# A change to a kernel

A Trainium2 kernel in raw Bass. Each change is traced through the code before it is run; then its result is given, and at the end why.

## The inputs

The reference program's inputs, by name, type and shape:

~~~text
x: float32 [3125, 256]
src: int32 [50000]
dst: int32 [50000]
edge_attr_2: float32 [50000, 2]
L0_gnn_W_forward: float32 [64, 256]
L0_gnn_W_reverse: float32 [64, 256]
L0_gnn_attn_forward: float32 [1, 4, 64]
L0_mix_Wq: float32 [4, 256, 256]
L0_mix_Wk: float32 [4, 256, 256]
L0_mix_Wv: float32 [4, 256, 256]
L0_mix_Wo: float32 [4, 256, 256]
L0_mix_bo: float32 [4, 256]
L0_mix_ln1_g: float32 [4, 256]
L0_mix_ln1_b: float32 [4, 256]
L0_mix_W1: float32 [4, 256, 1024]
L0_mix_b1: float32 [4, 1024]
L0_mix_W2: float32 [4, 1024, 256]
L0_mix_b2: float32 [4, 256]
L0_mix_ln2_g: float32 [4, 256]
L0_mix_ln2_b: float32 [4, 256]
L0_ffn_gate_w: float32 [256, 8]
L0_ffn_gate_b: float32 [8]
L0_ffn_W1: float32 [8, 256, 512]
L0_ffn_b1: float32 [8, 512]
L0_ffn_W2: float32 [8, 512, 256]
L0_ffn_b2: float32 [8, 256]
L1_gnn_weight: float32 [512, 256]
L1_gnn_bias: float32 [256]
L1_mix_w_qkv: float32 [256, 768]
L1_mix_b_qkv: float32 [768]
L1_mix_kln_g: float32 [32]
L1_mix_kln_b: float32 [32]
L1_mix_vln_g: float32 [32]
L1_mix_vln_b: float32 [32]
L1_mix_w1: float32 [256, 256]
L1_mix_b1: float32 [256]
L1_mix_w2: float32 [256, 256]
L1_mix_b2: float32 [256]
L1_ffn_Wr: float32 [256, 8]
L1_ffn_br: float32 [8]
L1_ffn_W1: float32 [8, 256, 256]
L1_ffn_b1: float32 [8, 256]
L1_ffn_g1: float32 [8, 256]
L1_ffn_be1: float32 [8, 256]
L1_ffn_m1: float32 [8, 256]
L1_ffn_v1: float32 [8, 256]
L1_ffn_W2: float32 [8, 256, 256]
L1_ffn_b2: float32 [8, 256]
L1_ffn_g2: float32 [8, 256]
L1_ffn_be2: float32 [8, 256]
L1_ffn_m2: float32 [8, 256]
L1_ffn_v2: float32 [8, 256]
L1_ffn_Wo: float32 [8, 256, 256]
L1_ffn_bo: float32 [8, 256]
~~~

## The kernel

This version passes the check below. Parts that the changes do not touch are left out, as marked.

~~~python
from contextlib import ExitStack, contextmanager
import concourse.bass as bass
from concourse import mybir
F32 = mybir.dt.float32
R32 = mybir.dt.float32r
I32 = mybir.dt.int32
ALU = mybir.AluOpType
ACT = mybir.ActivationFunctionType
AX = mybir.AxisListType
P = 128
D = 256
H = D // P
N = 3125
TP = 125
NT = N // TP
GT = 5
NG = NT // GT
TS = TP + 1
E = 50000
CH = 128
NCH = 400
RW = 100
RR = NCH // RW
CG = 10
NCG = NCH // CG
GC = CG // 2
PR = CG // 2
NPR = NCH // 2
W = 48
WS = 128
NW = 25
NP = NW * WS
MH = 4
MF = 64
TW = 2 * MF + 2 * MH
# ... lines 36 to 52 left out
def loop(engine, count, *tallies):
    start = [(t.base, t.n) for t, _ in tallies]
    with engine.Fori(0, count) as i:
        for (t, per), (b, n) in zip(tallies, start):
            t.base, t.n = i * per + (b + n), 0
        yield i
        for t, per in tallies:
            assert t.n == per, (t.n, per)
    for (t, per), (b, n) in zip(tallies, start):
        t.base, t.n = b, n + count * per
NL = 4
AH = 8
AD = D // AH
FF = 4 * D
FT = FF // P
NE = 8
MT = 4
SUB = ((0, 3), (3, 2))
A_SCALE = float(AD) ** -0.25
MW = MF + MH
KW = D + 1
# ... lines 74 to 79 stand in the diff
UB = 2
NU = NCH // UC
T_MOE = NT
TURN_LAG = 8
ACT_GO = 2 + MH
T_L1 = T_MOE + NT
T_FFN1 = T_L1 + NT
F_LAYER = 2 * FT * NG
F_MOE = NL * F_LAYER
NUN = 32
UT = 2 * P
F_RET = F_MOE + NUN * MT
F_FFN1 = F_RET + NG * 2 * 4
Y_MOE = NT
Y_EXP = Y_MOE + NT
Q_MOE = NG
Q_ROWS = Q_MOE
Q_L1 = Q_ROWS + NG
Q_FFN1 = Q_L1
# ... lines 99 to 119 left out
def build(nc, ctx, a, out):
    def sem(name):
        return ctx.enter_context(nc.semaphore(name))
    def sb(name, shape, dt=F32, scope=ctx):
        return scope.enter_context(nc.sbuf_tensor(name, shape, dt))
# ... lines 125 to 130 left out
    spill = dram("spill", (NCG, P, CG * MW))
# ... lines 132 to 136 left out
    z = sb("z", [TP, NT, D])
    srcT = sb("srcT", [P, NCH + 2 * CG], I32)
    relT = sb("relT", [P, NCH + UC])
    restT = sb("restT", [P, NCH])
    base_i = sb("base_i", [1, NPR], I32)
    posT = sb("posT", [P, NCH])
    slot_i = sb("slot_i", [1, RW], I32)
    side = sb("side", [TP, 2, RW])
    rest_i = sb("rest_i", [1, 1], I32)
    dinv = sb("dinv", [TP, NT])
    lng = sb("lng", [P, NL, 2, H])
    lnb = sb("lnb", [P, NL, 2, H])
    b1c = sb("b1c", [P, NL, FT])
    b1s = sb("b1s", [P, NL, FT])
    st6 = sb("st6", [TP, GT, 6])
    mv = sb("mv", [TP, GT, 2])
    ve = sb("ve", [TP, GT])
    sd = sb("sd", [TP, GT])
    rstd = sb("rstd", [TP, GT])
    m12 = sb("m12", [TP, 2, NT])
# ... lines 157 to 162 stand in the diff
    s0a = ExitStack()
    bnraw = sb("bnraw", [2 * 5 * NE, D], F32, s0a)
    bnp = sb("bnp", [P, 2, 5, NE * H], F32, s0a)
    bnh = sb("bnh", [P, 2, NE * H], F32, s0a)
    ohs1 = sb("ohs1", [P, WS], R32, s0a)
    iow1 = sb("iow1", [P, WS], F32, s0a)
    s0a.close()
    g1 = sb("g1", [TP, G_RING, D], F32, s0)
    g_sq = sb("g_sq", [TP, D], F32, s0)
    w_bn = sb("w_bn", [TP, NT, 6], F32, s0)
    w_mv = sb("w_mv", [TP, NT, 2], F32, s0)
    ss, ssr, w_ve, w_nm, w_rs, w_nr = [sb(k, [TP, NT], F32, s0) for k in ("ss", "ssr", "w_ve", "w_nm", "w_rs", "w_nr")]
    w_half = sb("w_half", [TP, 1], F32, s0)
    s0.close()
    hT = [sb(f"hT{k}", [P, H, GT, TS], R32) for k in range(2)]
    gf = sb("gf", [P, 2, 3 * TS])
    s0 = ExitStack()
    qT = sb("qT", [P, H, D], F32, s0)
    s0.close()
# ... lines 182 to 195 left out
    pa = ctx.enter_context(nc.psum_tensor("pa", [P, 3, 512], F32))
    pb = ctx.enter_context(nc.psum_tensor("pb", [P, 2, 512], F32))
# ... lines 198 to 203 left out
    m1 = sb("m1", [P, GC, MW], F32, sg)
    m2 = sb("m2", [P, 2, GC, MW], F32, sg)
# ... lines 206 to 223 left out
    wfr = sb("wfr", [MF, 2, D], F32, s1)
    att = sb("att", [MH, MF], F32, s1)
    attT = sb("attT", [MF, MH], F32, s1)
    wcf = sb("wcf", [P, H, TW], F32, s1)
    wcat = [sb(f"wcat{k}", [P, H, TW], R32, s1) for k in range(2)]
    s1_low = sb("s1_low", [P, 7264], F32, s1)
    trow = sb("trow", [TP, NT, TW], F32, s1)
    x_bn = sb("x_bn", [TP, NT, 6], F32, s1)
    x_mv = sb("x_mv", [TP, NT, 2], F32, s1)
    x_ve = sb("x_ve", [TP, NT], F32, s1)
    x_nm = sb("x_nm", [TP, NT], F32, s1)
    x_rs = sb("x_rs", [TP, NT], F32, s1)
    x_nr = sb("x_nr", [TP, NT], F32, s1)
    x_half = sb("x_half", [TP, GT], F32, s1)
    posf = sb("posf", [RW, RR, CH], F32, s1)
    wrapf = sb("wrapf", [RW, RR, CH], F32, s1)
    row_i = sb("row_i", [P, 1], I32, s1)
    rowf = sb("rowf", [P, 1], F32, s1)
    g_base, g_slot, g_node, g_first, g_end = [sb(k, [RW, 1], F32, s1) for k in ("g_base", "g_slot", "g_node", "g_first", "g_end")]
    g_thr = sb("g_thr", [RW, NT - 1], F32, s1)
    g_cmp = sb("g_cmp", [RW, NT - 1], F32, s1)
    g_diag = sb("g_diag", [RW, RW], F32, s1)
    s1.close()
# ... lines 247 to 253 stand in the diff
    ohs = sb("ohs", [P, WS], F32, s3)
    iow = sb("iow", [P, WS], F32, s3)
    acc = sb("acc", [MF + 1, MH + 1, NP], F32, s3)
    gout = sb("gout", [TP, 2, D], F32, s3)
    den = sb("den", [TP, 2, 2, MH], F32, s3)
    um = sb("um", [TP, TP], F32, s3)
    tri = sb("tri", [P, NE, NE], F32, s3)
    idi = sb("idi", [TP, NT], I32, s3)
    s3.close()
    s5 = ExitStack()
    qs = sb("qs", [TP, NT, D], F32, s5)
    hk = sb("hk", [TP, 2, GT, KW + 1], F32, s5)
    ks = sb("ks", [TP, 2, GT, D], F32, s5)
    rT = [sb(f"rT{k}", [P, H, GT, TS], R32, s5) for k in range(2)]
    nT = [sb(f"nT{k}", [P, H, 3, TS], R32, s5) for k in range(2)]
    s5r = ExitStack()
    wqkr = sb("wqkr", [P, H, 2 * D], F32, s5r)
    s5r.close()
    wqk = [sb(f"wqk{k}", [P, H, 2 * D], R32, s5) for k in (1, 0)][::-1]
# ... lines 273 to 275 left out
    w1 = [sb(f"w1{k}", [P, H, FF], R32, s5) for k in (1, 0)][::-1]
# ... lines 277 to 279 left out
    w2 = [sb(f"w2{k}", [P, FT, D], R32, s5) for k in (1, 0)][::-1]
    mo = [sb(f"mo{k}", [P, H, D], R32, s5) for k in range(2)]
    cs = sb("cs", [P, H, KW], F32, s5)
    cm = sb("cm", [P, H, P], F32, s5)
    bqb = sb("bqb", [TP, D], F32, s5)
    bor = sb("bor", [1, 2, D], F32, s5)
    b2r = sb("b2r", [2, 2, D], F32, s5)
    b2h = sb("b2h", [2, D], R32, s5)
    b2x = sb("b2x", [P, 2, D], R32, s5)
    minus = sb("minus", [P, TP], R32, s5)
    two_rows = sb("two_rows", [P, 1], F32, s5)
    quarter = sb("quarter", [1, P], F32, s5)
    wv = sb("wv", [P, H, D], F32, s5)
    wo = sb("wo", [P, H, D], F32, s5)
    kmx = sb("kmx", [TP, D], F32, s5)
    kmy = sb("kmy", [TP, D], F32, s5)
    kmt = sb("kmt", [P, H], F32, s5)
    kmr = sb("kmr", [P, 2, H], F32, s5)
    kmd = sb("kmd", [P, H], F32, s5)
    corr = sb("corr", [P, H], F32, s5)
# ... lines 300 to 306 stand in the diff
    n_nm, h_nm = [sb(f"{k}_nm", [TP, GT], F32, s5) for k in "nh"]
    n_rs, h_rs = [sb(f"{k}_rs", [TP, GT], F32, s5) for k in "nh"]
    n_nr, h_nr = [sb(f"{k}_nr", [TP, GT], F32, s5) for k in "nh"]
    s5.close()
    s5.close()
    sg.close()
    s6m = ExitStack()
    e1 = sb("e1", [P, 3, H, MT * P], F32, s6m)
    e2 = sb("e2", [P, NE, MT, D], F32, s6m)
    hid = sb("hid", [P, MT, UT], F32, s6m)
    hn2 = sb("hn2", [TP, GT, D], F32, s6m)
    xtT = sb("xtT", [P, 2, H, UT], F32, s6m)
    be6 = sb("be6", [P, NE, D], F32, s6m)
    xtok = sb("xtok", [P, 4, D], F32, s6m)
    yo = sb("yo", [P, 2, D], F32, s6m)
    b1r = sb("b1r", [P, NE, MT], F32, s6m)
    b1u = sb("b1u", [P, NUN, MT], F32, s6m)
    tabi = sb("tabi", [P, 2 * NUN], I32, s6m)
    uei = sb("uei", [1, NUN], I32, s6m)
# ... lines 326 to 414 left out
    wbank = [pa[:, 0], pa[:, 1], pa[:, 2], pb[:, 0], pb[:, 1]]
# ... lines 416 to 459 left out
    def bursts(m):
        k = NGA * UG + 5 * m
        at = k + UG - m % UG
        return (range(k, at), range(at, k + 5)) if m < NMA else (range(0), range(0))
    def chunk_landed(k):
        b = k % (UB * UG)
        return s[f"rw{b}"], (32 * len(range(b, NT, 4)) if b < 4 else past.get(f"rw{b}", 0)) + 16 * (k // (UB * UG) + 1)
    def chunk_used(k):
        n, c = divmod(k, UG)
        return (s["win_ps"], NPR + n + 1) if c == UG - 1 else (s["ch_used"], past["ch_used"] + n * (UG - 1) + c + 1)
    def groups_added(n):
        return NPR + PR + 2 * n
# ... lines 472 to 484 left out
    for n in ("stage x_ld edge_ld w_ld const pool_w dve_w dve_go act_go pe_go "
              "mvr sdr hn_ready t_ps t_hi t_lo y_ps y_used row_st "
              "settle_DVE settle_PE settle_Pool settle_SP settle_Activation gat0 gat1 msg_ready msg_st0 msg_st1 "
              "msg_ld0 msg_ld1 msg_one oh_ready wm_ready ax_ready win_ps win_used "
              "g_ps g_used out_st "
              "up_ps gf_done f_hi f_lo act_used "
              "sm_ld bo_ld b2_ready wq_ld wvo_ld w1_ld w2_ld wq_hi wq_lo bq_go bq_ps bq_ev w1_hi w1_lo b1_ps b1_ready w1b w2_hi w2_lo "
              "n_st n_rs n_ap n_T n_hi n_lo h_st h_rs h_ap h_T h_hi h_lo q_sm q_T q_hi q_lo m_ps m_add "
              "kp_ps k_ev qp_ps q_ev kmax km_T km_red km_d km_go bc_ps k_sub k_corr k_exp q_sub q_exp "
              "t_acc cs_up tn_go tn_T ta_go cx_ps cx_go mo_ps mo_hi mo_lo d_ps d_add "
              "xin_ld p6_ld lg_go ex_go cw_go e_ready "
              "t1_st0 t1_st1 t1_st2 t1_st3 t1_st4 z_ready p7_ld kv_go sq_go kv_ready pe7 dve7 g7 "
              "ra_ld ra_used ra_oh ra_mm ra_w rb_ld rb_in rb_oh rb_mm rb_w rb_sum "
              "cwt cwg_in row_go rw0 rw1 rw2 rw3 rw4 rw7 o1_ready "
              "p9_ld f_ld0 f_ld1 f_split bn_go act9").split():
        s[n] = sem(n)
    past = {}
    for new, old, value in (("e_ld0", "wq_ld", 128), ("e_ld1", "bo_ld", 128), ("e_ld2", "wvo_ld", 128), ("e_ld3", "sm_ld", 320),
                            ("row2_st0", "row_st", 32 * NG + 16), ("row2_st1", "x_ld", 32), ("x_ld1", "p7_ld", 0), ("x_ld2", "p9_ld", 0),
                            ("x_ld3", "f_ld0", 0), ("x_ld4", "f_ld1", 0), ("be6_ld", "w_ld", 48),
# ... lines 505 to 511 stand in the diff
        s[new], past[new] = s[old], value
    block = ctx.enter_context(nc.Block())
    xg = a["x"].rearrange("(g t p) d -> g p t d", g=NG, p=TP)
    og = out.rearrange("(g t p) d -> g p t d", g=NG, p=TP)
    def x_loaded(g):
        return s[f"x_ld{g}"] if g else s["x_ld"]
    def by_rows(dst, src_):
        for rows in (slice(0, 112), slice(112, TP)):
            yield dst[rows], src_[rows]
    def stage_end(eng, n):
        eng.drain().then_inc(s["stage"], 1)
        eng.wait_ge(s["stage"], 5 * n)
    def settle(eng):
        eng.sem_inc(s["settle_" + eng.engine.name], 1)
    def slot_free(t, j):
        return t + (2, 0, 1, 1, 1)[j]
    def hi_lo_products(ps, lhs, rhs, first=True, last=True):
        for n, (l, r) in enumerate(((0, 0), (0, 1), (1, 0))):
            mm = nc.tensor.matmul(ps, lhs(l), rhs(r), start=first and n == 0, stop=last and n == 2)
# ... lines 531 to 538 left out
    def expert_of(values, u):
        return bass.ds(values[u], 1)
# ... lines 541 to 575 left out
    def _(sp):
# ... lines 577 to 586 left out
        def edge_rows(to, flat, first, n, at=0, size=row, k=1):
            sp.dma_start(to[first:first + n, at * k:(at + size) * k],
                         flat[(first * row + at) * k:((first + n - 1) * row + at + size) * k].rearrange("(p e) -> p e", p=n)
                         ).then_inc(s["edge_ld"], 16)
        def pad_rows(to, flat, k=1):
# ... lines 592 to 640 left out
        def up_load(l):
            sp.dma_start(w1r[:, :, :], a["L0_mix_W1"][l].rearrange("(h p) n -> p h n", p=P)).then_inc(s["w1_ld"], 16)
        def down_load(l):
            sp.dma_start(w2r[:, :, :], a["L0_mix_W2"][l].rearrange("(c p) n -> p c n", p=P)).then_inc(s["w2_ld"], 16)
        def store_message(i):
            sp.wait_ge(s["msg_ready"], i + 1)
            sp.dma_start(spill[i // 2][:, i % 2 * GC * MW:(i % 2 + 1) * GC * MW],
                         m2[:, i % 2].rearrange("p c f -> p (c f)")).then_inc(s[f"msg_st{i % 2}"], 16)
        down_load(0)
        for i in range(MSG_HEAD):
            if i + 1 < NL:
                sp.wait_ge(s["b1_ps"], i + 1)
                bias_load(NL - 2 - i)
            store_message(i)
        for k, (l, g) in enumerate(slots):
            if g == 0 and l + 1 < NL:
                sp.wait_ge(s["qp_ps"], 3 * NG * (l + 1))
                sp.wait_ge(s["kp_ps"], 3 * NG * (l + 1))
                sp.wait_ge(s["mo_ps"], l + 1)
                sp.wait_ge(s["b2_ready"], l)
                layer_loads(l + 1)
            for i in range(MSG_SLOT[g]):
                if i == 2 and g == NG - 1 and l + 1 < NL:
                    sp.wait_ge(s["up_ps"], F_LAYER * (l + 1))
                    up_load(l + 1)
                    sp.wait_ge(s["act_used"], F_LAYER * (l + 1) + 4)
                    down_load(l + 1)
                store_message(msg_first[k] + i)
# ... lines 669 to 685 stand in the diff
                sp.wait_ge(s["ra_used"], n + 1)
                sp.dma_start(msg[:, 0].rearrange("p c f -> p (c f)"),
                             spill[bass.ds(n, 1)].rearrange("o p c -> p (o c)")).then_inc(s["ra_ld"], 16)
        stage_end(sp, 3)
        for e in range(NE):
            sp.dma_start(e2[:, e, :, :],
                         a["L0_ffn_W2"][e].rearrange("(c p) n -> p c n", p=P)).then_inc(s[f"e_ld{e // 2}"], 16)
            if e == 0:
                sp.dma_start(be6[:, :, :].rearrange("p e d -> p (e d)"),
                             a["L0_ffn_b2"].rearrange("(o e) d -> o (e d)", o=1).to_broadcast([P, NE * D])).then_inc(s["be6_ld"], 16)
                sp.dma_start(b1r[:, :, :], a["L0_ffn_b1"].rearrange("e (c p) -> p e c", p=P),
                             allow_slow_non_contiguous=True).then_inc(s["be6_ld"], 16)
            if e < NG:
                sp.wait_ge(s["hn_ready"], T_MOE + (e + 1) * GT + 1)
                for to, of in by_rows(table2.rearrange("(g t p) c -> g p t c", g=NG, p=TP)[e], gate_rows(e)[:, :, :]):
                    sp.dma_start(to, of).then_inc(s[f"row2_st{e % 2}"], 16)
        def p9(out_, in_):
            sp.dma_start(out_, in_).then_inc(s["p9_ld"], 16)
        for n in range(2):
# ... lines 705 to 708 left out
        sp.wait_ge(s["tab_go"], past["tab_go"] + 1)
# ... lines 710 to 717 left out
        for u in range(NUN):
            for i in range(2):
                sp.wait_ge(s["yo_go"], past["yo_go"] + 2 * u + i + 1)
# ... lines 721 to 772 left out
    def _(pool):
# ... lines 774 to 801 left out
        def fetch(i):
# ... lines 803 to 806 left out
            for c in range(GC):
                pool.indirect_dma_start(out=gat[:, i % 2, c, :], out_offset=None, in_=table0,
                                        in_offset=bass.IndirectOffsetOnAxis(ap=srcT[:, i * GC + c:i * GC + c + 1], axis=0)
                                        ).then_inc(s[f"gat{i % 2}"], 16)
        def n_root(l, g, part):
# ... lines 812 to 814 left out
            me.link(pool, nc.gpsimd.tensor_tensor(n_rs[:, j], n_ve[:, j], mhalf[:, j], ALU.pow))
            nc.gpsimd.tensor_tensor(n_nr[:, j], n_nm[:, j], n_rs[:, j], ALU.mult).then_inc(s["n_rs"], 1)
        def h_root(l, g, part):
# ... lines 818 to 820 left out
            me.link(pool, nc.gpsimd.tensor_tensor(h_rs[:, j], h_ve[:, j], mhalf[:, j], ALU.pow))
            nc.gpsimd.tensor_tensor(h_nr[:, j], h_nm[:, j], h_rs[:, j], ALU.mult).then_inc(s["h_rs"], 1)
        me(nc.gpsimd.memset(mhalf[:, :], -0.5))
# ... lines 824 to 827 left out
        def fetch_next(i):
            if i + 2 < 2 * NCG:
# ... lines 830 to 839 left out
                fetch_next(g - 1)
        for l in range(NL):
            more = l + 1 < NL
            if l:
                n_root(l, NG - 1, 1)
            for part in range(2):
                h_root(l, 0, part)
            for g in range(NG):
                i = msg_first[group(l, g)]
                if more and g:
                    n_root(l + 1, g - 1, 1)
                fetch_next(i)
                if g + 1 < NG:
                    for part in range(2):
                        h_root(l, g + 1, part)
                fetch_next(i + 1)
                if more:
                    n_root(l + 1, g, 0)
                for n in range(2, MSG_SLOT[g]):
# ... lines 859 to 866 stand in the diff
        def weigh_hots(n):
            if n == 0:
# ... lines 869 to 874 stand in the diff
                                        ex[:, cols, 0:MH - 1].unsqueeze(3).to_broadcast([P, k, MH - 1, W]),
# ... lines 876 to 883 stand in the diff
                me(nc.gpsimd.tensor_tensor(z[:, t, :], z[:, t, :], xin[:, t, :], ALU.add))
        me(nc.gpsimd.memset(tri[:, :, :], 1.0))
        me(nc.gpsimd.memset(um[:, :], 1.0))
        me(nc.gpsimd.memset(bnh[:, :, :], -0.5))
        me(nc.gpsimd.iota(idi[:, :], pattern=[[TP, NT]], base=0, channel_multiplier=1))
        me.join(pool)
        me(nc.gpsimd.affine_select(out=tri[:, :, :], in_=tri[:, :, :], compare_op=ALU.is_ge, fill=0.0,
                                   base=-1, pattern=[[1, NE], [-1, NE]], channel_multiplier=0))
        me(nc.gpsimd.affine_select(out=um[:, :], in_=um[:, :], compare_op=ALU.is_ge, fill=0.0,
                                   base=-1, pattern=[[1, TP]], channel_multiplier=-1))
        me.join(pool)
        pool.nop().then_inc(s["const"], 1)
        stage_end(pool, 3)
        for n in range(NT + 3):
            if n < NT:
                pool.wait_ge(s["g_used"], n + 1)
                nc.gpsimd.tensor_tensor(z[:, n, :], z[:, n, :], gout[:, n % 2, :], ALU.add).then_inc(s["z_add"], 1)
            if n >= 3:
                t = n - 3
                pool.wait_ge(s["z_ve"], past["z_ve"] + 2 * (t + 1))
                me.link(pool, nc.gpsimd.tensor_tensor(rs6[:, 2, t:t + 1], rs6[:, 0, t:t + 1], mhalf[:, 0:1], ALU.pow))
                me.join(pool)
                nc.gpsimd.tensor_tensor(rs6[:, 3, t:t + 1], rs6[:, 1, t:t + 1], rs6[:, 2, t:t + 1], ALU.mult).then_inc(s["z_nr"], 1)
        for b in range(2):
            pool.wait_ge(s[f"row2_st{b}"], past[f"row2_st{b}"] + 32 * len(range(b, NG, 2)))
        pool.wait_ge(s["tab_go"], past["tab_go"] + 2)
        for u in range(NUN):
            if u >= 2:
                pool.wait_ge(s["xg_T"], past["xg_T"] + u - 1)
            for i in range(2):
                pool.indirect_dma_start(out=xtok[:, u % 2 * 2 + i, :], out_offset=None, in_=table2,
                                        in_offset=bass.IndirectOffsetOnAxis(ap=tabi[:, 2 * u + i:2 * u + i + 1], axis=0)
# ... lines 916 to 919 left out
        for i in range(2):
            pool.wait_ge(s[f"yo_st{i}"], past[f"yo_st{i}"] + 16 * NUN)
        for t in range(NT):
            if t >= 4:
                pool.wait_ge(s["cg_used"], past["cg_used"] + t - 3)
            for k in range(2):
                pool.indirect_dma_start(out=cg_rows(t, k), out_offset=None, in_=yslots,
                                        in_offset=bass.IndirectOffsetOnAxis(ap=si[:, k * NT + t:k * NT + t + 1], axis=0)
                                        ).then_inc(s[f"cg_ld{t % 4}"], 16)
        with pool.If(rest_flag(pool) == 1):
            for j in range(GT):
                pool.wait_ge(s[f"t1_st{j}"], 32 * NG)
            with pool.Fori(0, NU) as n:
                pool.wait_ge(s["rb_in"], n + 1)
                settle(pool)
                for c in range(UC):
                    pool.indirect_dma_start(out=x_rows[:, 0, c, :].bitcast(F32), out_offset=None, in_=table1,
                                            in_offset=bass.IndirectOffsetOnAxis(ap=idx1[:, c:c + 1], axis=0)
                                            ).then_inc(s["rb_ld"], 16)
            pool.wait_ge(s["rb_sum"], 1)
        def fetch_groups(groups):
            for k in range(groups.start * UG, groups.stop * UG):
# ... lines 942 to 944 left out
                at = edge_group(n) * UG + c
                pool.indirect_dma_start(out=x_rows[:, n % UB, c, :].bitcast(F32), out_offset=None, in_=table1,
                                        in_offset=bass.IndirectOffsetOnAxis(ap=srcT[:, at:at + 1], axis=0)
# ... lines 948 to 977 left out
    def _(pe):
# ... lines 979 to 999 left out
        for w in range(2):
            for h in range(H):
                nc.tensor.transpose(pb[:, 0, (w * H + h) * MF:(w * H + h + 1) * MF],
                                    wfr[:, w, h * P:(h + 1) * P], ident[0:MF, 0:MF])
        nc.tensor.transpose(pb[0:MF, 1, 0:MH], att[:, :], ident[0:MH, 0:MH]).then_inc(s["pe_go"], 1)
# ... lines 1005 to 1049 left out
        def down(F, f, tiles, rhs, first, last, banks=unit_banks[0]):
# ... lines 1051 to 1099 left out
        def mix_product(l, g, p):
# ... lines 1101 to 1104 left out
            ring.used = (s["m_add"], J + 1)
# ... lines 1106 to 1302 left out
        pe.wait_ge(s["dve_go"], 5 + RR)
        nc.tensor.transpose(pb[0:MH, 0, 0:P], hmax[:, :], ident[:, :]).then_inc(s["pe_go"], 1)
        pe.wait_ge(s["dve_go"], 6 + RR)
        nc.tensor.matmul(pb[:, 1, 0:MH], ones[0:MH, :], hd4[:, :], start=True, stop=True).then_inc(s["pe_go"], 1)
        pe.wait_ge(s["dve_go"], 7 + RR)
        for _ in range(9):
            nc.tensor.matmul(pt[:, 0, 0:P], ones[:, :], ones[:, :], start=True, stop=True)
        for n in range(NCG):
            b = n % 2
            pe.wait_ge(s["msg_one"], n + 1)
            for q in range(PR):
                pe.wait_ge(s["wm_ready"], 2 * n + (1 if q < 2 else 2))
                pe.wait_ge(s["ax_ready"], n * PR + q + 1)
                if n:
                    pe.wait_ge(s["win_used"], (n - 1) * PR + q + 1)
                if q == 0:
                    if n >= 2:
                        pe.wait_ge(s["deg_used"], past["deg_used"] + (n - 1) * PR)
                    hots = ohd[:, b].rearrange("p (q k) w -> p q k w", k=2)
                    for k in range(2):
# ... lines 1323 to 1329 stand in the diff
            pe.wait_ge(s["win_used"], NPR)
            with pe.Fori(0, NCG * NW) as w:
                for c in range(CG):
                    pe.wait_ge(s["ra_oh"], w * CG + (c + 1))
                    nc.tensor.matmul(pb[0:MF + 1, 0, 0:MH * WS], msg[:, 0, c, 0:MF + 1],
                                     ohr.rearrange("p k w -> p (k w)"), start=c == 0, stop=c == CG - 1)
                    nc.tensor.matmul(pg[0:MF + 1, 0, 0:WS], msg[:, 0, c, 0:MF + 1], ohs[:, :],
                                     start=c == 0, stop=c == CG - 1).then_inc(s["ra_mm"], 1)
        stage_end(pe, 3)
        def turn_sums(t):
            if t >= 3:
                pe.wait_ge(s["g_used"], t - 2)
            for k in range(MH + 1):
                last = nc.tensor.transpose(pa[0:TP, t % 3, k * (MF + 1):(k + 1) * (MF + 1)],
                                           acc[:, k, t * TP:(t + 1) * TP], ident[0:MF + 1, 0:MF + 1])
            last.then_inc(s["g_ps"], 1)
        def x_cols(g, u, k, r):
            first, n = SUB[u]
            return xT[r][:, bass.ds(g, 1) if not isinstance(g, int) else slice(g, g + 1), k,
# ... lines 1349 to 1375 left out
        for g in range(NG):
            pe.wait_ge(s["hot_w"], past["hot_w"] + (g + 1) * GT)
# ... lines 1378 to 1382 left out
        def x_turn(u):
            pe.wait_ge(s[f"xg_ld{u % 2}"], past[f"xg_ld{u % 2}"] + 32 * (u // 2 + 1))
            if u >= 2:
                pe.wait_ge(s["xg_up"], past["xg_up"] + u - 1)
# ... lines 1387 to 1391 left out
        def expert_up(u, f):
            F = F_MOE + u * MT + f
            pe.wait_ge(s["xg_up"], past["xg_up"] + u + 1)
            pe.wait_ge(s[f"uw_ld{u % 3}"], past[f"uw_ld{u % 3}"] + 16 * (u // 3 + 1))
# ... lines 1396 to 1400 left out
        def expert_down(u, f):
            F = F_MOE + u * MT + f
            pe.wait_ge(s["gf_done"], F + 3)
            if f == 0 and u >= 2:
                pe.wait_ge(s["yo_go"], past["yo_go"] + 2 * (u - 1))
# ... lines 1406 to 1418 left out
        pe.wait_ge(s["tab_go"], past["tab_go"] + 1)
        experts = unit_experts(mybir.EngineType.PE)
        for b in range(4):
            pe.wait_ge(s[f"e_ld{b}"], past[f"e_ld{b}"] + 32)
        pe.wait_ge(s["tab_go"], past["tab_go"] + 2)
# ... lines 1424 to 1458 left out
        with pe.If(rest_flag(pe) == 1):
            with pe.Fori(0, NU * NT) as w:
# ... lines 1461 to 1466 left out
        def chunk_sums(q, to):
# ... lines 1468 to 1474 left out
            last.then_inc(s["win_ps" if c == UG - 1 else "ch_used"], 1)
# ... lines 1476 to 1486 left out
        def kv_sums(t):
            pe.wait_ge(s["kv_ready"], t + 1)
            j = t % GT
            at = {"start": t == 0, "stop": t == NT - 1}
            for h in range(H):
                nc.tensor.matmul(s_banks[h][:, 0:P + 1], kv[:, 4 * j + h, 0:P], kv[:, 4 * j + 2 + h, 0:P + 1], **at)
            nc.tensor.matmul(v_bank[:, 0:D].rearrange("p (h c) -> p h c", h=H), ones[0:TP, :], kv[:, 4 * j + 2:4 * j + 4, 0:P], **at
# ... lines 1494 to 1659 left out
    def _(act):
# ... lines 1661 to 1758 left out
        def w1_upper(l):
            act.wait_ge(*((s["w1_ld"], 16 * l) if l else (s["w1b"], 16 * NL)))
# ... lines 1761 to 1765 left out
        def w2_upper(l):
            act.wait_ge(s["w2_ld"], 16 * (l + 1))
# ... lines 1768 to 1844 left out
            act.wait_ge(s["mo_ps"], l + 1)
            nc.scalar.activation(mo[0][:, :, :], b_bank.rearrange("p (h d) -> p h d", h=H), ACT.Copy).then_inc(s["mo_hi"], 1)
            for part in range(2):
                h_apply(l, 0, part)
            for p in range(2):
                h_upper(l, 0, p)
            mix_hidden(l, 0, 0)
            for g in range(NG):
                mix_slot(l, g)
        stage_end(act, 2)
        nc.scalar.activation(ex[:, 0, 0:1], ones[:, 0:1], ACT.Exp).then_inc(s["act_go"], 1)
        nc.scalar.activation(acc[:, MH, :], ones[0:MF + 1, 0:1].to_broadcast([MF + 1, NP]), ACT.Copy,
                             scale=0.0).then_inc(s["act_go"], 1)
        act.wait_ge(s["act_go"], 1)
        act.wait_ge(s["dve_go"], 7 + RR)
        for h in range(MH):
            nc.scalar.activation(ex[:, :, h], score[:, :, h], ACT.Exp, bias=hmb[:, h:h + 1]).then_inc(s["act_go"], 1)
        act.wait_ge(s["act_go"], 2 + MH)
        for n in range(NCG):
# ... lines 1864 to 1869 stand in the diff
        stage_end(act, 3)
        for n in range(NT + 1):
            if n < NT:
                act.wait_ge(s["z_nr"], past["z_nr"] + n + 1)
                if n >= 2 * GT:
                    if n % GT == 0:
                        act.wait_ge(s[f"row2_st{n // GT % 2}"], past[f"row2_st{n // GT % 2}"] + 32 * (n // GT // 2))
                    act.wait_ge(s["t_ps"], T_MOE + n - GT + 1)
                nc.scalar.activation(gate_rows(n // GT)[:, n % GT, :], z[:, n, :], ACT.Identity, bias=rs6[:, 3, n:n + 1],
                                     scale=rs6[:, 2, n:n + 1]).then_inc(s["hn_ready"], 1)
            if n:
                act.wait_ge(s["t_ps"], GT + T_MOE + n)
                if n >= 3:
                    act.wait_ge(s["y_ps"], Y_MOE + n - 2)
                nc.scalar.activation(hn_T(n - 1)[:, :, 0:TP], pt[:, (n - 1) % 2, 0:H * P].rearrange("p (h c) -> p h c", h=H)[:, :, 0:TP],
                                     ACT.Copy).then_inc(s["t_hi"], 1)
        act.wait_ge(s["ex_go"], 1)
        nc.scalar.activation(lg6[:, :, :], lg6[:, :, :], ACT.Exp).then_inc(s["ex_go"], 1)
        for g in range(NG):
# ... lines 1889 to 1893 left out
        act.wait_ge(s["b1_go"], past["b1_go"] + 1)
# ... lines 1895 to 1901 left out
        act.wait_ge(s["yo_go"], past["yo_go"] + 2 * NUN)
        act.wait_ge(s["y_ps"], Y_EXP + 2 * NUN)
        for i in range(2):
            act.wait_ge(s[f"yo_st{i}"], past[f"yo_st{i}"] + 16 * NUN)
# ... lines 1906 to 1953 left out
        def unit_hidden(F, f, to, n, func, bias, scale=1.0, free=None):
# ... lines 1955 to 1975 left out
        def split_upper(w, part):
# ... lines 1977 to 1980 left out
            at = slice(part * 3, part * 3 + 3)
            nc.scalar.activation(fw[w % 2][0][:, at, :], fraw[:, at, :], ACT.Copy).then_inc(s["e_ready"], 1)
# ... lines 1983 to 2045 left out
    def _(dve):
# ... lines 2047 to 2080 left out
        nc.vector.tensor_copy(attT[:, :], pb[0:MF, 1, 0:MH]).then_inc(s["dve_go"], 1)
        for w in range(2):
            for h in range(H):
                me(nc.vector.tensor_copy(wcf[:, h, w * MW:w * MW + MF], pb[:, 0, (w * H + h) * MF:(w * H + h + 1) * MF]))
        dve.wait_ge(s["pe_go"], 2)
        for w in range(2):
            for h in range(H):
                me(nc.vector.tensor_copy(wcf[:, h, w * MW + MF:(w + 1) * MW],
# ... lines 2089 to 2127 left out
        def edge_outside(part):
            if part == 0:
                me.link(dve, nc.vector.tensor_scalar(tmpf[:, :, :], relf[:, :, :], 0.0, None, ALU.is_lt))
                me.link(dve, nc.vector.scalar_tensor_tensor(flat(restf), flat(relf), float(W), flat(tmpf), ALU.is_ge, ALU.max))
# ... lines 2132 to 2200 left out
        def zt(t, n=1):
            part = z[:, t:t + n, :] if isinstance(t, int) else z[:, bass.ds(t, n), :]
            return part.rearrange("p o d -> p (o d)") if n == 1 else part
        def tile_of(x, t, lo, hi):
            part = x[:, t:t + 1, lo:hi] if isinstance(t, int) else x[:, bass.ds(t, 1), lo:hi]
# ... lines 2206 to 2224 left out
        me(nc.vector.memset(srcT[:, NCH:NCH + 2 * CG], 0))
# ... lines 2226 to 2246 left out
        def h_stats(l, g, part):
            G, (first, n) = group(l, g), SUB[part]
            dve.wait_ge(s["m_add"], 3 * G + 2 + part)
# ... lines 2250 to 2281 left out
        def mix_add(l, g, p):
# ... lines 2283 to 2285 left out
            nc.vector.tensor_tensor(zs(t, n), zs(t, n), two(mix_bank(l, g, p), n), ALU.add).then_inc(s["m_add"], 1)
        def ffn_add(l, g, t):
# ... lines 2288 to 2292 left out
            at = z[:, g * GT + t, :]
            nc.vector.tensor_tensor(at, at, d_banks[(G * GT + t) % 3][0:TP, 0:D], ALU.add).then_inc(s["d_add"], 1)
# ... lines 2295 to 2396 left out
        def message(i):
# ... lines 2398 to 2401 left out
            weight = [dirT[:, k, i * GC:(i + 1) * GC].unsqueeze(2).to_broadcast([P, GC, MW]) for k in range(2)]
            me(nc.vector.tensor_tensor(m1[:, :, :], gat[:, b, :, 0:MW], weight[0], ALU.mult))
            me(nc.vector.tensor_tensor(m2[:, b], gat[:, b, :, MW:2 * MW], weight[1], ALU.mult))
# ... lines 2405 to 2407 left out
            me(nc.vector.scalar_tensor_tensor(score[:, i * GC:(i + 1) * GC, :], m2[:, b, :, MF:MW], 0.2, m2[:, b, :, MF:MW], ALU.mult, ALU.max))
        def score_max(k):
            first, last = (msg_first[group(k, 0)] if k else 0), (msg_first[group(k + 1, 0)] if k + 1 < NL else 2 * NCG)
# ... lines 2411 to 2592 left out
        dve.wait_ge(s["pe_go"], 5 + RR)
        nc.vector.scalar_tensor_tensor(hmb[:, :], pb[:, 1, 0:MH], -1.0, ones[:, 0:MH], ALU.mult, ALU.mult).then_inc(s["dve_go"], 1)
        def one_hots(n):
            nc.vector.tensor_tensor(ohd[:, n % 2], iota[:, 0:W].unsqueeze(1).to_broadcast([P, CG, W]),
                                    relT[:, n * CG:(n + 1) * CG].unsqueeze(2).to_broadcast([P, CG, W]),
                                    ALU.is_equal).then_inc(s["oh_ready"], 1)
        def window_starts(n):
            return nc.values_load_multi_w_load_instructions(
                base_i[0:1, n * PR:(n + 1) * PR], engines=[mybir.EngineType.DVE], min_val=0, max_val=N - 1,
                skip_runtime_bounds_check_because="stage 1 clamps every window's start to 0..N - 1")[1]
        def add_windows(n, starts):
            for q, at in enumerate(starts):
                dve.wait_ge(s["win_ps"], n * PR + q + 1)
                if n * PR + q:
                    dve.wait_ge(s["win_used"], n * PR + q)
                nc.vector.tensor_tensor(acc[:, 0:MH, bass.ds(at, W)], acc[:, 0:MH, bass.ds(at, W)],
                                        wbank[q][0:MF + 1, 0:MH * W].rearrange("p (k n) -> p k n", k=MH),
                                        ALU.add).then_inc(s["win_used"], 1)
                if n * PR + q:
# ... lines 2612 to 2622 stand in the diff
                dve.wait_ge(s["act_go"], 2)
            add_windows(n, window_starts(n))
        dve.wait_ge(s["win_used"], NPR)
        dve.wait_ge(s["deg_used"], past["deg_used"] + NPR)
        dve.wait_ge(s["act_go"], 2 + MH)
        dve.nop().then_inc(s["win_used"], PR)
        def rest_one_hots(k, column, nodes, one_hot, free, ready):
            dve.wait_ge(free, k + 1)
            settle(dve)
            nc.vector.tensor_tensor(one_hot[:, 0:TP], nodes[:, 0:TP], restT[:, bass.ds(column, 1)].to_broadcast([P, TP]),
                                    ALU.is_equal).then_inc(ready, 1)
        with dve.If(rest_flag(dve) == 1):
            mr = Tally(s["ra_w"])
            dve.nop().then_inc(s["ra_mm"], 1)
            with loop(dve, NCG, (mr, 2 + (CG + 3) * NW)) as n:
                dve.wait_ge(s["ra_mm"], n * (NW * CG) + 1)
                dve.nop().then_inc(s["ra_used"], 1)
                dve.wait_ge(s["ra_ld"], n * 16 + 16)
                settle(dve)
                mr(nc.vector.memset(msg[:, 0, :, MF:MF + 1], 1.0))
# ... lines 2643 to 2645 left out
                with loop(dve, NW, (mr, CG + 3)) as w:
                    for c in range(CG):
                        dve.wait_ge(s["ra_mm"], (n * NW + w) * CG + (c + 1))
                        settle(dve)
                        mr.link(dve, nc.vector.tensor_tensor(ohs[:, :], iow[:, :], restT[:, bass.ds(n * CG + c, 1)].to_broadcast([P, WS]),
                                                             ALU.is_equal))
                        nc.vector.tensor_tensor(ohr, ohs[:, :].unsqueeze(1).to_broadcast([P, MH, WS]),
                                                ex[:, bass.ds(n * CG + c, 1), :].rearrange("p o h -> p (o h)").unsqueeze(2).to_broadcast([P, MH, WS]),
                                                ALU.mult).then_inc(s["ra_oh"], 1)
                    dve.wait_ge(s["ra_mm"], (n * NW + w) * CG + (CG + 1))
                    settle(dve)
                    at = acc[:, 0:MH, bass.ds(w * WS, WS)]
                    mr(nc.vector.tensor_tensor(at, at, pb[0:MF + 1, 0, 0:MH * WS].rearrange("p (k n) -> p k n", k=MH), ALU.add))
                    at = acc[:, MH:MH + 1, bass.ds(w * WS, WS)].rearrange("p o n -> p (o n)")
                    mr(nc.vector.tensor_tensor(at, at, pg[0:MF + 1, 0, 0:WS], ALU.add))
# ... lines 2661 to 2663 left out
        def by_feature(t):
            return pa[0:TP, t % 3, 0:(MH + 1) * (MF + 1)].rearrange("p (k f) -> p k f", k=MH + 1)
        def sums(t):
            dve.wait_ge(s["g_ps"], t + 1)
            ps = by_feature(t)
            me(nc.vector.tensor_scalar(den[:, t % 2, 0, :], ps[:, 0:MH, MF], 1e-10, None, ALU.add))
            summed = me.value
            me(nc.vector.tensor_scalar(dinv[:, t:t + 1], ps[:, MH, MF:MF + 1], 1.0, None, ALU.max))
# ... lines 2672 to 2700 left out
        for n in range(NT + 2):
            if n + 1 < NT:
                summed = sums(n + 1)
            if n >= 2:
                t = n - 2
                dve.wait_ge(s["z_add"], past["z_add"] + t + 1)
                me(nc.vector.bn_stats(st6[:, t % GT, :], zt(t)))
                spread = me.value
            if n < NT:
                dve.wait_ge(me.sem, inverted)
                nc.vector.tensor_tensor(gout[:, n % 2, :].rearrange("p (h f) -> p h f", h=MH), by_feature(n)[:, 0:MH, 0:MF],
                                        den[:, n % 2, 1, :].unsqueeze(2).to_broadcast([TP, MH, MF]), ALU.mult).then_inc(s["g_used"], 1)
# ... lines 2713 to 2797 left out
        dve.wait_ge(s["be6_ld"], past["be6_ld"] + 32)
        dve.wait_ge(s["pe_go"], 11 + RR)
        dve.wait_ge(s["tab_go"], past["tab_go"] + 1)
# ... lines 2801 to 2807 left out
        def x_keep(u):
            dve.wait_ge(s["xg_T"], past["xg_T"] + u + 1)
# ... lines 2810 to 2812 left out
        def keep_y(u):
            for i in range(2):
# ... lines 2815 to 2819 left out
                if u:
                    dve.wait_ge(s[f"yo_st{i}"], past[f"yo_st{i}"] + 16 * u)
                nc.vector.tensor_tensor(yo[:, i, :], y_banks[u % 2][i][:, 0:D],
                                        be6[:, expert_of(experts, u), :].rearrange("p o d -> p (o d)"), ALU.add).then_inc(s["yo_go"], 1)
# ... lines 2824 to 2867 left out
        def lower_rows(t):
            dve.wait_ge(s["t_hi"], T_L1 + t + 3)
            at = slice(t % GT * TS, t % GT * TS + TP)
            nc.vector.tensor_tensor(xT[1][:, t // GT, :, at], pt[:, t % 2, 0:H * P].rearrange("p (h c) -> p h c", h=H)[:, :, 0:TP],
                                    xT[0][:, t // GT, :, at], ALU.subtract).then_inc(s["t_lo"], 1)
        def table_lower(t):
            dve.wait_ge(s["tr_hi"], past["tr_hi"] + t + 1)
# ... lines 2875 to 2882 left out
        for g in range(NG):
            before = (g - 1) * GT
            for j in range(GT):
                t = g * GT + j
                dve.wait_ge(s[f"cg_ld{t % 4}"], past[f"cg_ld{t % 4}"] + 32 * (t // 4 + 1))
# ... lines 2888 to 2897 left out
                dve.wait_ge(s["cg_used"], past["cg_used"] + t + 1)
# ... lines 2899 to 2909 left out
        def one_hots1(n):
            if n < NGR:
                at = edge_group(n) * UG
                nc.vector.tensor_tensor(oh1[:, n % UB], iota[:, 0:TP].unsqueeze(1).to_broadcast([P, UG, TP]),
                                        posT[:, at:at + UG].unsqueeze(2).to_broadcast([P, UG, TP]), ALU.is_equal).then_inc(s["o1_ready"], 1)
# ... lines 2915 to 2925 left out
        def add_group(n, sums):
            at, g = window_start(n), edge_group(n)
            dve.wait_ge(s["win_ps"], NPR + n + 1)
            dve.wait_ge(s["win_used"], groups_added(n))
            for k in range(2):
                to = acc1[:, k:k + NT, :][:, bass.ds(at, 1), :].rearrange("p o d -> p (o d)")
# ... lines 2932 to 2952 left out
        dve.wait_ge(s["acc1_0"], past["acc1_0"] + 1)
        with dve.If(rest_flag(dve) == 1):
            mr = Tally(s["rb_w"])
            dve.nop().then_inc(s["rb_mm"], 1)
            with loop(dve, NU, (mr, 1 + 2 * NT)) as n:
                dve.wait_ge(s["rb_mm"], n * (NT * UC) + 1)
                settle(dve)
                nc.vector.tensor_copy(idx1[:, :], srcT[:, bass.ds(n * UC, UC)]).then_inc(s["rb_in"], 1)
# ... lines 2961 to 2964 left out
                with loop(dve, NT, (mr, 2)) as w:
# ... lines 2966 to 2969 left out
                    at_ = acc1[:, bass.ds(w, 1), :].rearrange("p o d -> p (o d)")
# ... lines 2971 to 3051 left out
        for h in range(H):
            at = slice(h * P, (h + 1) * P)
            rest = slice((1 - h) * P, (2 - h) * P)
            me(nc.vector.tensor_tensor(rwf[:, h, at], pa[:, h, at], ident[:, :], ALU.add))
# ... lines 3056 to 3088 left out
        def split_lower(w, part):
            dve.wait_ge(s["e_ready"], 2 * w + part + 1)
            at = slice(part * 3, part * 3 + 3)
            low = nc.vector.tensor_tensor(fw[w % 2][1][:, at, :], fraw[:, at, :], fw[w % 2][0][:, at, :], ALU.subtract)
# ... lines 3093 to 3112 left out
        def out_lower(h):
            t = TILES[h]
            dve.wait_ge(s["t_hi"], T_FFN1 + h + 3)
            at = slice(t % GT * TS, t % GT * TS + TP)
            nc.vector.tensor_tensor(xT[1][:, t // GT, :, at], pt[:, h % 2, 0:H * P].rearrange("p (h c) -> p h c", h=H)[:, :, 0:TP],
                                    xT[0][:, t // GT, :, at], ALU.subtract).then_inc(s["t_lo"], 1)
# ... lines 3119 to 3196 left out
~~~

## The check

Each version is built for the chip and then run in the instruction-level simulator with its race detector on. The run must end, and the outputs must be finite and agree with the reference within bounds. A version can fail by a data race, a semaphore race, a deadlock, NaN or inf, wrong values, a read of memory that it has not written, or a refusal by the build. The simulator fills memory that was never written with NaN and refuses most reads of bytes that still belong to an earlier tile. The race detector takes semaphore waits and drains, with what follows from them, as order. Queue order serves between TensorE's matmuls and transposes, except in the row-tile case below; on another engine it does not order a compute instruction's write after an earlier compute instruction's read, whatever the distance. It also counts as data races, when nothing orders them, two engines on one PSUM bank and 32-partition quadrant, reads included; two matmuls from different row tiles of one tiling mode into one bank and quadrant; and two Pool instructions in which different Q7 cores both read or both write the same 16 partitions, the cores being counted from each operand's start partition. A wait on an engine's compute instruction covers its earlier compute instructions. Most reads of SBUF or PSUM bytes last written under another tensor's name are refused, padding included.

## Change 1, to the kernel above

~~~diff
--- before.py
+++ after.py
@@ -74,6 +74,7 @@
 PAIRS = ((0, 2), (2, 1), (3, 2))
 RING = (0, 1, 2, 0, 1)
 MSG_HEAD = 4
+MSG_RING = 4
 MSG_SLOT = (3, 4, 4, 4, 4)
 UC = 2
 UG = RR
@@ -157,6 +158,7 @@
     si = sb("si", [P, 2 * NT], I32)
     r7 = sb("r7", [TP, 3, NT])
     hn = sb("hn", [TP, GT, D])
+    mhalf = sb("mhalf", [TP, GT])
     s0 = ExitStack()
     bns = sb("bns", [P, NE, 4, H], F32, s0)
     bne = sb("bne", [P, 2, 4, H], F32, s0)
@@ -247,7 +249,7 @@
     s3 = ExitStack()
     xin = sb("xin", [TP, NT, D], F32, s3)
     ex = sb("ex", [P, NCH, MH], F32, s3)
-    msg = sb("msg", [P, 2, CG, MW], F32, s3)
+    msg = sb("msg", [P, MSG_RING, CG, MW], F32, s3)
     ohx = sb("ohx", [P, 2, CG, MH, W], F32, s3)
     ohd = sb("ohd", [P, 2, CG, W], R32, s3)
     ohd_one = sb("ohd_one", [P, MF + 1], R32, s3)
@@ -300,7 +302,6 @@
     cr = sb("cr", [P, H], F32, s5)
     qm = sb("qm", [TP, GT * AH], F32, s5)
     qr = sb("qr", [TP, GT * AH], F32, s5)
-    mhalf = sb("mhalf", [TP, GT], F32, s5)
     n_bn, h_bn = [sb(f"{k}_bn", [TP, GT, 6], F32, s5) for k in "nh"]
     n_mv, h_mv = [sb(f"{k}_mv", [TP, GT, 2], F32, s5) for k in "nh"]
     n_ve, h_ve = [sb(f"{k}_ve", [TP, GT], F32, s5) for k in "nh"]
@@ -505,7 +506,8 @@
                             ("z_add", "tn_T", NL), ("z_ve", "cx_ps", NL), ("z_nr", "cx_go", NL), ("hot_w", "bq_ps", NL), ("b1_go", "bq_ev", NL), ("deg_used", "mo_ps", NL),
                             ("tab_go", "tn_go", NL), ("acc1_0", "ta_go", NL), ("xg_ld0", "gat0", 16 * GC * NCG), ("xg_ld1", "gat1", 16 * GC * NCG),
                             ("xg_T", "n_T", 3 * NG * NL), ("xg_up", "n_hi", 3 * NG * NL),
-                            ("yo_go", "m_add", 3 * NG * NL), ("uw_ld0", "msg_st0", 16 * NCG), ("uw_ld1", "msg_st1", 16 * NCG), ("uw_ld2", "msg_ld0", 8 * NCG), ("yo_st0", "w1_ld", 48), ("yo_st1", "w2_ld", 64),
+                            ("yo_go", "m_add", 3 * NG * NL), ("uw_ld0", "msg_st0", 16 * NCG), ("uw_ld1", "msg_st1", 16 * NCG), ("uw_ld2", "msg_ld0", 4 * NCG), ("msg_ld2", "w1_ld", 48), ("msg_ld3", "w2_ld", 64),
+                            ("yo_st0", "w1_ld", 48 + 4 * NCG), ("yo_st1", "w2_ld", 64 + 4 * NCG),
                             ("rw5", "gat0", 16 * GC * NCG + 16 * NUN), ("rw6", "gat1", 16 * GC * NCG + 16 * NUN), ("ch_used", "bc_ps", NL * NG),
                             ("cg_ld0", "rw0", 0), ("cg_ld1", "rw1", 0), ("cg_ld2", "rw2", 0), ("cg_ld3", "rw3", 0),
                             ("cg_used", "d_add", GT * NL * NG), ("tr_hi", "q_hi", 3 * NG * NL)):
@@ -669,17 +671,17 @@
         for b in range(2):
             sp.wait_ge(s[f"msg_st{b}"], 16 * NCG)
         stage_end(sp, 2)
-        for b in range(2):
+        for b in range(MSG_RING):
             sp.dma_start(msg[:, b].rearrange("p c f -> p (c f)"), spill[b]).then_inc(s[f"msg_ld{b}"], 16)
         for to, of in by_rows(xin[:, :, :], a["x"].rearrange("(t p) d -> p t d", p=TP)):
             sp.dma_start(to, of).then_inc(s["xin_ld"], 16)
         sp.dma_start(gw6[:, :, :], a["L0_ffn_gate_w"].rearrange("(h p) e -> p h e", p=P)).then_inc(s["p6_ld"], 16)
         sp.dma_start(lgb6[:, :], a["L0_ffn_gate_b"].rearrange("(o e) -> o e", o=1).to_broadcast([TP, NE])).then_inc(s["p6_ld"], 16)
-        with sp.Fori(1, NCG // 2) as i:
-            for b in range(2):
-                sp.wait_ge(s["win_ps"], (i * 2 + b - 1) * PR)
+        with sp.Fori(1, NCG // MSG_RING) as i:
+            for b in range(MSG_RING):
+                sp.wait_ge(s["win_ps"], (i * MSG_RING + (b - MSG_RING + 1)) * PR)
                 sp.dma_start(msg[:, b].rearrange("p c f -> p (c f)"),
-                             spill[bass.ds(i * 2 + b, 1)].rearrange("o p c -> p (o c)")).then_inc(s[f"msg_ld{b}"], 16)
+                             spill[bass.ds(i * MSG_RING + b, 1)].rearrange("o p c -> p (o c)")).then_inc(s[f"msg_ld{b}"], 16)
         with sp.If(rest_flag(sp) == 1):
             sp.wait_ge(s["win_ps"], NPR)
             with sp.Fori(0, NCG) as n:
@@ -859,8 +861,9 @@
                     fetch_next(i + n)
         stage_end(pool, 2)
         def ones_column(n):
-            pool.wait_ge(s[f"msg_ld{n % 2}"], 16 * (n // 2) + 16)
-            nc.gpsimd.memset(msg[:, n % 2, :, MF:MF + 1], 1.0).then_inc(s["msg_one"], 1)
+            b = n % MSG_RING
+            pool.wait_ge(s[f"msg_ld{b}"], past.get(f"msg_ld{b}", 0) + 16 * (n // MSG_RING + 1))
+            nc.gpsimd.memset(msg[:, b, :, MF:MF + 1], 1.0).then_inc(s["msg_one"], 1)
         nc.gpsimd.memset(acc[:, 0:2, :], 0.0).then_inc(s["const"], 1)
         ones_column(0)
         ones_column(1)
@@ -869,6 +872,8 @@
                 pool.wait_ge(s["act_go"], 1 + MH)
             pool.wait_ge(s["oh_ready"], n + 1)
             for at in (slice(0, 4), slice(4, CG)):
+                if n >= 2:
+                    pool.wait_ge(s["win_ps"], (n - 2) * PR + at.stop // 2)
                 cols = slice(n * CG + at.start, n * CG + at.stop)
                 k = at.stop - at.start
                 nc.gpsimd.tensor_tensor(ohx[:, n % 2, at, 0:MH - 1, :], ohd[:, n % 2, at, :].bitcast(F32).unsqueeze(2).to_broadcast([P, k, MH - 1, W]),
@@ -876,8 +881,8 @@
                                         ALU.mult).then_inc(s["wm_ready"], 1)
         for n in range(NCG):
             weigh_hots(n)
-            if n >= 2:
-                ones_column(n)
+            if n + 2 < NCG:
+                ones_column(n + 2)
             if n == 0:
                 pool.wait_ge(s["xin_ld"], 32)
             for t in range(n * NT // NCG, (n + 1) * NT // NCG):
@@ -1323,7 +1328,7 @@
                         nc.tensor.matmul(pt[0:MF + 1, b, 0:PR * W].rearrange("p (q w) -> p q w", q=PR), ohd_one[:, :], hots[:, :, k, :],
                                          start=k == 0, stop=k == 1)
                 for c in (2 * q, 2 * q + 1):
-                    last = nc.tensor.matmul(wbank[q][0:MF + 1, 0:MH * W], msg[:, b, c, 0:MF + 1],
+                    last = nc.tensor.matmul(wbank[q][0:MF + 1, 0:MH * W], msg[:, n % MSG_RING, c, 0:MF + 1],
                                             ohx[:, b, c].rearrange("p k w -> p (k w)"), start=c == 2 * q, stop=c == 2 * q + 1)
                 last.then_inc(s["win_ps"], 1)
         with pe.If(rest_flag(pe) == 1):
@@ -1864,6 +1869,8 @@
             b = n % 2
             act.wait_ge(s["oh_ready"], n + 1)
             for q in range(PR):
+                if n >= 2:
+                    act.wait_ge(s["win_ps"], (n - 2) * PR + q + 1)
                 for c in (2 * q, 2 * q + 1):
                     last = nc.scalar.mul(ohx[:, b, c, MH - 1, :], ohd[:, b, c, :].bitcast(F32), ex[:, n * CG + c, MH - 1:MH])
                 last.then_inc(s["ax_ready"], 1)
@@ -2612,11 +2619,14 @@
                     dve.wait_ge(s["deg_used"], past["deg_used"] + n * PR + q)
                 degrees = acc[:, MH:MH + 1, bass.ds(at, W)].rearrange("p o n -> p (o n)")
                 nc.vector.tensor_tensor(degrees, degrees, pt[0:MF + 1, n % 2, q * W:(q + 1) * W], ALU.add).then_inc(s["deg_used"], 1)
+                if q == 1 and n + 2 < NCG:
+                    dve.wait_ge(s["wm_ready"], 2 * (n + 1))
+                    dve.wait_ge(s["ax_ready"], (n + 1) * PR)
+                    one_hots(n + 2)
         me.link(dve, nc.vector.tensor_copy(ohd_one[:, :], ones[:, 0:MF + 1]))
         one_hots(0)
+        one_hots(1)
         for n in range(NCG):
-            if n + 1 < NCG:
-                one_hots(n + 1)
             if n == 0:
                 me.link(dve, nc.vector.memset(acc[:, 2:MH, :], 0.0))
                 dve.wait_ge(s["const"], 4)
~~~

### Trace

**Step 1. Hunks.**
- `MSG_RING = 4` is new.
- `mhalf` moves from scope `s5` to the outer scope.
- `msg` goes from 2 to 4 slots.
- Aliases: `uw_ld2` base becomes `4 * NCG`; `msg_ld2`/`msg_ld3` ride on `w1_ld`/`w2_ld` at 48/64; the `yo_st0`/`yo_st1` bases grow by `4 * NCG`.
- SP: four first loads, then `Fori(1, 10)` with four loads per trip.
- Pool: `ones_column` uses four slots and runs two groups ahead; `weigh_hots` gains a `win_ps` wait per half.
- PE: reads `msg[:, n % MSG_RING]`.
- Act: a `win_ps` wait per pair before writing `ohx`.
- DVE: `one_hots(n + 2)` is issued inside `add_windows(n)` at q = 1, behind `wm_ready` and `ax_ready`; `one_hots(1)` goes before the loop; the old issue of `one_hots(n + 1)` is removed.

Constants: NCG = 40, PR = 5, CG = 10, NPR = 200.

**Step 2. Space and moved addresses.** `msg` grows from 2·10·68·4 = 5440 to 10880 bytes a partition. The printed `s3` tensors are xin 25600, ex 6400, msg 10880, ohx 15360, ohd 3840, ohd_one 260, ohs and iow 1024, acc 64000, gout 2048, den 64, um 500, tri 256 and idi 100, about 130.3 KB (was 124.9 KB). The printed outer tensors come to about 54 KB. With `m1`, `m2`, `score` and `gat` the sum stays near 205 KB, but some allocations are left out, so no exact total can be formed.

Does the larger `s3` cover something of `s5` that lives on? The printed `s5` tensors before `mhalf` add up to about 126 KB, above the old `s3` end and below the new one. `mhalf` is written in stage 2 and read after stage 3 in `tensor_tensor(..., mhalf[:, 0:1], ALU.pow)`, so it would have been overwritten by `s3` data. The move to the outer scope closes this: its bytes are shared with nothing, and `memset(mhalf[:, :], -0.5)` still comes before every printed read. The other printed `s5` names (`qs`, `n_*`, `h_*`, `kmx`) have no printed use after stage 2. `e1`/`e2` occupy low bytes of `s6m`, and `e2` loads after stage 3 while `acc` is still read; `acc` moves up by 5440 bytes, away from them. The places of `gw6`, `lgb6` and `rs6` are left out.

**Step 3. Alias counts.** `w1_ld`: `up_load(l + 1)` runs for three layers, 48, matching `act.wait_ge(s["w1_ld"], 16 * l)` up to l = 3. `w2_ld`: `down_load` four times, 64. Each `msg_ld` gets 1 + 9 = 10 loads, 160 = `4 * NCG`. Hence `uw_ld2` starts at 160, `yo_st0` at 208, `yo_st1` at 224: all match. Can stage-2 increments of `w1_ld` mix with the new ones? Act waits for 48 and 64 in stage 2, and the stage barrier lies between. The printed alias list holds no other user of `msg_ld0` or `msg_ld1`.

**Step 4. SP loop against readers of `msg`.** Group m = 4i + b goes to slot b, whose former user is m − 4. The wait is `(i * 4 + (b - 3)) * PR` = (m − 3)·5, the full count for group m − 4.
- i = 1, b = 0: wait 5, group 0 done.
- i = 5, b = 2: group 22, wait 95, groups 0..18 done.
- i = 9, b = 3: group 39, wait 180, groups 0..35 done.

The spill index ends at 39, inside NCG. The DMA overwrites Pool's ones too; that order goes through `msg_one`, PE and `win_ps`. The next load of a slot also follows the wait on the previous one by the same chain, so no two increments of one `msg_ld` are in flight together.

**Step 5. `ones_column`.** Calls are 0 and 1 ahead, then n + 2 for n = 0..37, each group once. Group 2: b = 2, wait 48 + 16. Group 7: b = 3, wait 64 + 32. Group 39: b = 3, wait 64 + 160. The final value is exactly the number reached. `past.get` returns 0 for slots 0 and 1. PE waits `msg_one` ≥ n + 1 and reads `msg[:, n % 4]`: the same slot as the memset, with DMA data ordered by Pool's wait.

Can Pool stall forever? At trip n it needs load n + 2, thus `win_ps` ≥ (n − 1)·5, groups up to n − 2. Those need only Pool work of earlier trips, so no cycle arises here.

**Step 6. `ohx` reuse.** The removed DVE placement used to imply that group n − 2 was finished before `oh_ready` reached n + 1. It no longer does: `oh_ready` for n + 2 can fire with group n's pairs 2..4 unread. Does the new code replace the order? Pool half `0:4` waits `(n-2)*5 + 2`, pairs 0 and 1 read; half `4:10` waits `+5`, all read. Act waits `(n-2)*5 + q + 1` before chunks 2q and 2q + 1. At n = 2: 2 and 5 for Pool, 1..5 for Act. At n = 39: 187 and 190 for Pool, 186..190 for Act. `win_ps` is attached to the last matmul of the pair, which completes in order. The slots are exact, and the same waits order each engine's write over its own write of group n − 2. Pool writes heads 0..2 and Act head 3, so they do not meet.

**Step 7. `ohd` reuse.** `one_hots(n + 2)` writes slot n % 2. Readers of group n are Pool, Act and PE's degree matmuls.
- Pool: `wm_ready` ≥ 2(n + 1), both halves of groups 0..n.
- Act: `ax_ready` ≥ 5(n + 1), all pairs.
- PE: the degree matmuls are issued at q = 0, before the increment `n*5 + 1`; DVE at q = 1 has waited for `n*5 + 2`, which covers earlier matmuls.

n = 0: waits 2, 5 and win_ps 2, writes slot 0. n = 20: 42, 105 and 102. n = 37: 76, 190 and 187, producing group 39. With `one_hots(0)` and `(1)` ahead, `oh_ready` gets 40 increments. `one_hots(1)` fills slot 1, unused before. `ohd_one` is written earlier on DVE and reaches PE through `oh_ready` and `wm_ready`.

**Step 8. Does the DVE wait in mid-group make a cycle?** DVE in group n at q = 1 needs all of Pool's and Act's group n. They need `oh_ready` n + 1 (issued in group n − 2) and `win_ps` up to (n − 1)·5, already met since DVE finished group n − 1. Pool also passes `ones_column(n + 1)` in trip n − 1, needing groups up to n − 3. At n = 0 Pool needs `act_go` 1 + MH and Act 2 + MH, set by exps that depend on `dve_go` 7 + RR, incremented before this code. `const` ≥ 4 comes from Pool's `acc` memset ahead of `ones_column(0)`. The suspected cycle does not close.

**Step 9. PSUM.** PE's `win_used` and `deg_used` waits are unchanged: group n writes `wbank[q]` after window (n − 1, q) is added, and `pt` bank n % 2 after `(n-1)*PR` degree additions. Running further ahead in one-hots does not loosen them.

**Step 10. Rest branch.** It reloads `msg[:, 0]` after `win_ps` ≥ 200, so every matmul over the ring is complete.

**Step 11. Weighing.** No fault was found. The riskiest new access is DVE's overwrite of `ohd[:, n % 2]` in the middle of group n, closed by `wait_ge(s["wm_ready"], 2 * (n + 1))`, `wait_ge(s["ax_ready"], (n + 1) * PR)` and the `win_ps` wait at q = 1. What remains open is the address of unprinted tensors beside the grown `s3`. The version is expected to pass.

Verdict before the run: it passes the check (chance of passing: 87 in 100).

### Result

The version passed the check. It also gave the right result on a Trainium2 chip.

## Why change 1 passed

A near version read memory that it had not written, or went out of bounds:

~~~text
RuntimeError: Attempt to read data for sbuf tensor mhalf (id: 169) accessed memory that's potentially conflicting with
  - acc (line 125, 
~~~

From that version to this one:

~~~diff
--- before.py
+++ after.py
@@ -159,4 +159,5 @@
     r7 = sb("r7", [TP, 3, NT])
     hn = sb("hn", [TP, GT, D])
+    mhalf = sb("mhalf", [TP, GT])
     s0 = ExitStack()
     bns = sb("bns", [P, NE, 4, H], F32, s0)
@@ -302,5 +303,4 @@
     qm = sb("qm", [TP, GT * AH], F32, s5)
     qr = sb("qr", [TP, GT * AH], F32, s5)
-    mhalf = sb("mhalf", [TP, GT], F32, s5)
     n_bn, h_bn = [sb(f"{k}_bn", [TP, GT, 6], F32, s5) for k in "nh"]
     n_mv, h_mv = [sb(f"{k}_mv", [TP, GT, 2], F32, s5) for k in "nh"]
~~~

The easiest place to break was the address of `mhalf`, not the new ring. In the near version `mhalf` still came from `s5`, behind about 126144 bytes of printed `s5` tensors. The printed `s3` tensors grew from 124892 to 130332 bytes when `msg` gained two slots. By those sums, and if both scopes start at the same address, `acc` now spans 63364 to 127364 and takes in `mhalf`; with the smaller `msg` it ended at 121924. Pool writes `memset(mhalf[:, :], -0.5)` in stage 2 but reads `mhalf[:, 0:1]` in the `ALU.pow` after stage 3, when `acc` has been written. The message names exactly this pair, `mhalf` and `acc`. The outer-scope line `mhalf = sb("mhalf", [TP, GT])` keeps those bytes out of every scope that is reused. The rule, that most reads of bytes last written under another tensor's name are refused, comes from the check and the message.

The other risks are closed in code. `ohx` reuse waits for `(n - 2) * PR + at.stop // 2` on Pool and `(n - 2) * PR + q + 1` on Act. `ohd` reuse waits on `wm_ready`, `ax_ready` and the `win_ps` wait at q = 1. Each `msg` slot reload waits until group m − 4 is fully multiplied.

The trace in hindsight. The forecast was right. Step 2 decided it: it placed `mhalf` "above the old `s3` end and below the new one" and closed that by the move to the outer scope. It did not name `acc` as the overlapping tensor; the sums give it. Steps 4 to 8 close the ring, `ohx`, `ohd` and the possible cycle, and their counts hold on recounting. The total "near 205 KB" rested on left-out allocations, and so did the placing of `s6m`. The pass settles the open doubt that the larger `s3` might run out of space or overlap another tensor that lives on; the chip run also gave the right result.

To carry over. When a buffer in a closed and reused scope grows, recompute the new end of that scope against every tensor of the sibling scopes that is still read later, and check that such a tensor sits in a scope that stays open or at bytes that no other tensor's write reaches before its last read.
